# A change to a kernel

A Trainium2 kernel in raw Bass. Each change is traced through the code before it is run; then its result is given, and at the end why.

## The inputs

From the reference program:

~~~python
kernel_name = 'mk_adaln_d2_jaxref_r8_8c1278'
~~~

The reference program's inputs, by name, type and shape:

~~~text
L0_attn_x: float32 [8, 256, 128]
L0_attn_W_dkv: float32 [128, 32]
L0_attn_W_uk: float32 [32, 512]
L0_attn_W_uv: float32 [32, 512]
L0_attn_W_dq: float32 [128, 64]
L0_attn_W_uq: float32 [64, 512]
L0_attn_W_qr: float32 [64, 256]
L0_attn_W_kr: float32 [128, 32]
L0_attn_W_out: float32 [512, 128]
L0_attn_idx_wq: float32 [128, 256]
L0_attn_idx_wk: float32 [128, 64]
L0_attn_idx_w: float32 [4]
L0_attn_raw_delta: float32 [16]
L0_ffn_wqkv: float32 [2, 128, 1536]
L0_ffn_q_scale: float32 [2, 64]
L0_ffn_k_scale: float32 [2, 64]
L0_ffn_wo: float32 [2, 512, 128]
L0_ffn_ln_g: float32 [2, 128]
L0_ffn_ln_b: float32 [2, 128]
L0_ffn_w1: float32 [2, 128, 682]
L0_ffn_b1: float32 [2, 682]
L0_ffn_w2: float32 [2, 341, 128]
L0_ffn_b2: float32 [2, 128]
L0_c: float32 [8, 128]
L0_wmod: float32 [128, 768]
L1_attn_W_qkv: float32 [384, 128]
L1_attn_b_qkv: float32 [384]
L1_attn_W_out: float32 [128, 128]
L1_attn_b_out: float32 [128]
L1_ffn_gate_w: float32 [16, 128]
L1_ffn_expert_bias: float32 [16]
L1_ffn_w_gate: float32 [16, 128, 128]
L1_ffn_w_up: float32 [16, 128, 128]
L1_ffn_w_down: float32 [16, 128, 128]
L1_ffn_shared_gate_w: float32 [128, 128]
L1_ffn_shared_up_w: float32 [128, 128]
L1_ffn_shared_down_w: float32 [128, 128]
L1_c: float32 [8, 128]
L1_wmod: float32 [128, 768]
~~~

## The kernel

This version passes the check below. Parts that the changes do not touch are left out, as marked.

~~~python
import collections
import math
from contextlib import ExitStack
import numpy as np
import concourse.bass as bass
from concourse import mybir
F32 = mybir.dt.float32
BF16 = mybir.dt.bfloat16
U32 = mybir.dt.uint32
ALU = mybir.AluOpType
ACT = mybir.ActivationFunctionType
AX = mybir.AxisListType
P = 128
B, L, D = 8, 256, 128
NS = 2
ROUNDS = B // NS
NT = L // P
H, DH, DR, DC, DQ = 8, 64, 32, 32, 64
IH = 4
LW, RANKS = 64, 32
GT = L - LW
GP = 4
NG = GT // GP
GF = DC + 2 * DR
WIN = 64
HID = 341
HC = [128, 128, 85]
E1, TOPK = 16, 8
H1, D1, HR = 16, 8, 16
WMAX = 192
# ... lines 31 to 42 left out
def shape_constants():
# ... lines 44 to 54 left out
    one = np.ones((DC, RANKS))
# ... lines 56 to 75 left out
    c["mask_w"] = np.where(np.concatenate([ok0, ok1], 1), 0, MASKED).astype(f)
    s0, s1 = np.arange(LW + RANKS)[None, :], np.arange(WMAX)[None, :]
    m0 = np.where(s0 < LW, np.where(s0 <= i - LW, 0, EXCLUDED), np.where(s0 > i, FORWARD, EXCLUDED))
    m0[:LW] = 0
    m1 = np.where(s1 <= i + P - LW, 0, EXCLUDED)
    c["mask_i"] = np.concatenate([m0, m1], 1).astype(f)
# ... lines 82 to 88 stand in the diff
SLOTS = ([("F0", 1.2), ("N0a", 1.2), ("N0b", 2.0), ("F1", 3.5), ("F2", 2.2), ("F3", 2.5), ("F4", 2.8), ("F5", 2.8),
          ("F6", 2.8), ("F7", 2.8), ("F8", 4.0), ("F9", 5.0), ("F10", 4.0),
          ("G0", 2.5), ("G1", 2.6), ("G2", 2.6), ("G3", 3.0), ("G4", 2.6), ("G5", 3.5), ("G6", 3.5), ("G7", 3.0),
          ("A0", 3.0), ("A1", 4.0), ("A2", 4.0), ("A3", 4.0), ("A4", 4.0), ("A5", 2.5), ("A6", 4.0), ("A7", 2.5), ("A8", 2.5),
# ... lines 93 to 151 left out
    "expert_act": ["route_exp", "x_res", "e_silu", "e_silu", "e_silu"] + ["e_tmp", "e_silu", "e_silu"] * 3 + ["e_tmp"],
    "expert_dve": ["comb_ready", "e_hidden"] + ["e_sum", "e_hidden", "e_hidden"] * 4 + ["e_sum"],
# ... lines 154 to 160 stand in the diff
    def __init__(self, sig, s):
        self.sig, self.s, self.r, self.sent = sig, s, 0, collections.Counter()
    def at(self, name, n, r=None):
        r = self.r if r is None else r
        if name in ALONE:
            return self.sig(f"{name}{self.s}"), ALONE[name] * r + n
        group = IN_ORDER[GROUP[name]]
        if n == 0:
            r, n = r - 1, group.count(name)
        places = [i + 1 for i, other in enumerate(group) if other == name]
        return self.sig(f"{GROUP[name]}{self.s}"), len(group) * r + places[n - 1]
    def one(self, name):
        if name in ALONE:
            return self.sig(f"{name}{self.s}"), 1
        group = IN_ORDER[GROUP[name]]
        assert group[self.sent[GROUP[name]] % len(group)] == name, name
        self.sent[GROUP[name]] += 1
        return self.sig(f"{GROUP[name]}{self.s}"), 1
class Steps:
    def __init__(self, eng, sem):
        self.eng, self.sem, self.n = eng, sem, 0
    def mark(self, ins):
        ins.then_inc(self.sem, 1)
        self.n += 1
        return self.n
    def wait(self, n=None):
        self.eng.wait_ge(self.sem, self.n if n is None else n)
    def link(self, ins):
        self.mark(ins)
        self.wait()
ARENA = 12320
class Views:
    def __init__(self, base):
        def part(first, n, rows=P):
            return base[0:rows, first:first + n]
        def three(first, a, n, rows=P):
            return part(first, a * n, rows).rearrange("p (a n) -> p a n", a=a)
        def four(first, a, c, n, rows=P):
# ... lines 199 to 207 stand in the diff
        self.kv_rem = [three(2720 + 192 * i, NT, GF) for i in range(2)]
        self.irel = part(3104, 1024)
        self.q_tmp = [part(3104 + 256 * i, 256) for i in range(4)]
        self.qi = part(4128, 768)
        self.qb = three(4128, H, GF)
        self.cqT = part(4896, L, DQ)
        self.iscore = [part(5152, LW + RANKS), part(5152 + LW + RANKS, WMAX)]
        self.top8 = three(5440, NT, RANKS)
        self.topi = part(5504, NT * RANKS).bitcast(U32).rearrange("p (k n) -> p k n", k=NT)
        self.topb = part(5568, NT * RANKS // 2).bitcast(BF16).rearrange("p (k n) -> p k n", k=NT)
        self.qa = three(5600, H, DC + DR)
        self.gathT = three(3104, NG, DC)
        self.gsc = three(4640, 3, 512)
        self.pdiag = four(4640, NG, GP, H)
# ... lines 222 to 228 stand in the diff
        self.PTa = [part(2176, 768), part(7712, 768)]
        self.kT, self.qT = three(1536, 4, L), three(2560, 4, L)
        self.v = three(3584, 2, 512)
        self.v_mid = three(4608, 4, DH, LW)
        self.own = [part(5120 + 1024 * k, 1024) for k in range(2)]
# ... lines 234 to 254 left out
def program(nc, A, out, idx_scratch, score_scratch):
    ctx = ExitStack()
    with ctx:
# ... lines 258 to 260 left out
        def sig(name):
            if name not in sems:
                sems[name] = ctx.enter_context(nc.semaphore(name))
            return sems[name]
# ... lines 265 to 280 left out
        ident = packed("ident")
        mask_i = packed("mask_i")
        source = packed("source")
        cT = packed("cT")
        w_kv = packed("w_kv")
# ... lines 286 to 292 left out
        ln_gb = packed("ln_gb")
        w1 = weight("w1", [P, 2, 2 * HID], late_loads)
        b1 = packed("b1")
# ... lines 296 to 317 left out
        hot = [hot_ring[:, 0, :], hot_ring[:, 1, :], idxb[:, 0:LW * RANKS], idxb[:, LW * RANKS:2 * LW * RANKS]]
# ... lines 319 to 345 left out
        still = mean_mat[:, :].bitcast(BF16)
# ... lines 347 to 350 left out
        ropeC = sb("ropeC", [P, 6, DR])
        ropeS = sb("ropeS", [P, 6, DR])
# ... lines 353 to 365 left out
        ps = ctx.enter_context(nc.psum_tensor("ps", [P, 8, 512], F32))
        def cols(k):
            return slice(P * k, P * k + P)
        def keys(T):
            return P if T == 0 else WMAX
# ... lines 371 to 382 left out
        def sync_stream(sp, s):
# ... lines 384 to 386 left out
            for r in range(ROUNDS):
                b = NS * r + s
                of.r = r
                for name, _ in SLOTS:
# ... lines 391 to 397 left out
                    if name == "F9":
                        last = before_in_gather(s, r)
                        if last is not None:
                            sp.wait_ge(*Signals(sig, last[0]).at("gather_mm", 12, last[1]))
                        sp.wait_ge(*at("idx_saved", 32))
# ... lines 403 to 406 left out
                    if name in ("G3", "G5", "G7"):
                        n = ("G3", "G5", "G7").index(name)
                        sp.wait_ge(*at("gsc_ready", n + 1))
                        to = score_scratch[s, n, :].rearrange("(m q c) -> q m c", q=4, c=512)
                        for q in range(4):
                            sp.dma_start(to[q], m.gsc[32 * q:32 * q + 32, n, :]).then_inc(sig(f"gsc_saved{s}"), 16)
                    if name in ("G4", "G6", "A0"):
                        n = ("G4", "G6", "A0").index(name)
                        T, p0 = (0, LW) if n == 0 else (1, LW * (n - 1))
                        sp.wait_ge(*at("gsc_saved", 64 * (n + 1)))
                        if n == 0 and r > 0:
                            sp.wait_ge(*at("y_stored", 0))
# ... lines 419 to 432 stand in the diff
                        sp.dma_start(m.x_tok, src).then_inc(sig(f"x_loaded{s}"), 16)
                    if name == "E6":
                        sp.wait_ge(*at("y_ready", 1))
                        sp.dma_start(out[b, :, :].rearrange("(t p) d -> p t d", p=P), m.y).then_inc(sig(f"y_stored{s}"), 16)
                    yield name
        @block.sync
        def _(sp):
            sp.dma_start(delta_row, A["raw_delta"].to_broadcast([P, DR // 2])).then_inc(sig("delta_loaded"), 16)
            sp.dma_start(delta_col, A["delta_col"]).then_inc(sig("delta_loaded"), 16)
            for dst, src in packed_loads:
                sp.dma_start(dst, src).then_inc(sig("packed_loaded"), 16)
            sp.dma_start(mem[0].x_tok, A["x"][0, :, :].rearrange("(t p) d -> p t d", p=P)).then_inc(sig("x_loaded0"), 16)
            sp.dma_start(wmod, A["wmod"]).then_inc(sig("wmod_loaded"), 16)
            for dst, src in absorb_loads:
                sp.dma_start(dst, src).then_inc(sig("absorb_loaded"), 16)
            sp.dma_start(mem[1].x_tok, A["x"][1, :, :].rearrange("(t p) d -> p t d", p=P)).then_inc(sig("x_loaded1"), 16)
            for dst, src in table_rows:
                n = dst.shape[-1] if len(dst.shape) == 2 else dst.shape[1] * dst.shape[2]
                flat = dst if len(dst.shape) == 2 else dst.rearrange("p a n -> p (a n)")
                sp.dma_start(flat, src.to_broadcast([P, n])).then_inc(sig("table_loaded"), 16)
            for dst, src in table_loads:
                sp.dma_start(dst, src).then_inc(sig("table_loaded"), 16)
            for dst, src in late_loads:
                sp.dma_start(dst, src).then_inc(sig("late_loaded"), 16)
# ... lines 457 to 461 left out
        def tensor_stream(pe, s):
# ... lines 463 to 470 left out
            def ln_center(n, src):
                mm(bank[1][:, 0:L], center_mat[:, :], src, start=True, stop=True).then_inc(*one("ln_center"))
# ... lines 473 to 476 left out
            def gather(p):
                n = p // 2
                if p == 0:
                    pe.wait_ge(*at("kv_split", 5))
# ... lines 481 to 484 left out
                if p == 0:
                    keep_busy(bank[0][:, 0:L])
# ... lines 487 to 498 stand in the diff
                keep_busy(bank[2][:, 0:L])
                pe.wait_ge(*at("gath_evac", 4 * n + 4))
                for blk in range(4):
                    for q in range(4):
                        t = 64 * n + 16 * q + 4 * blk
                        c0 = RANKS * (t - 64 * n)
# ... lines 505 to 513 left out
            def att_scores(u):
# ... lines 515 to 518 left out
                else:
                    pe.wait_ge(*at("u_bias", u))
                for i in range(2):
                    for j in range(2):
                        rows_ = slice(DH * j, DH * j + DH)
# ... lines 524 to 526 left out
            def turn_probs(g, u, probs, tail):
# ... lines 528 to 531 left out
                pe.wait_ge(*at("u_prob", 4 * g + u + 1))
# ... lines 533 to 547 left out
            def att_values(u):
                T, PT = u // 2, m.PTa[u % 2]
                values_wait(0, u)
                for h in range(4):
                    lat = m.kvsrc[:, 0, 0:DC] if T == 0 else m.ckv_b
                    last = mm(bank[3][32 * h:32 * h + 32, 0:P], lat, PT[:, cols(h)], start=True, stop=(T == 0))
                if T == 1:
                    for h in range(4):
                        rows_ = slice(64 * (h % 2), 64 * (h % 2) + 64)
# ... lines 557 to 562 stand in the diff
                if u > 0:
                    pe.wait_ge(*at("u_bias", 4 * l + u + 4))
                for i in range(2):
                    for j in range(2):
                        rows_ = slice(DH * j, DH * j + DH)
                        last = mm(bank[j][:, n * i:n * i + n], m.qT[rows_, 2 * half + i, cols(T)],
                                  m.kT[rows_, 2 * half + i, key_cols(T)], start=True, stop=True)
                last.then_inc(*one("u_mm"))
# ... lines 571 to 573 left out
            def win_values(l, u):
# ... lines 575 to 581 left out
                if T == 1:
                    for i in range(2):
                        for j in range(2):
                            h = 4 * half + 2 * i + j
                            rows_ = slice(DH * j, DH * j + DH)
                            mid = m.v_mid[:, h // 2, :] if j == 0 else m.v[rows_, 0, DH * h:DH * h + DH]
                            last = mm(bank[3][rows_, cols(i)], mid, PT[rows_, 512 + P * i:640 + P * i],
                                      start=False, stop=(i == 1))
                last.then_inc(*one("u_pv"))
            def queries_keys(l, k):
                for j in range(2):
                    mm(bank[2 * k + j], m.sh[:, cols(k)], wqkv[:, l, 512 * j:512 * j + 512], start=True, stop=True)\
                        .then_inc(*one("qk_mm"))
            def values(l, c):
                mm(bank[c], m.sh[:, cols(c)], wqkv[:, l, 1024:], start=True, stop=True).then_inc(*one("v_mm"))
            def turn_queries(l, k, to):
                keep_busy(bank[to][:, 0:L])
# ... lines 599 to 627 left out
            def expert_ups(i):
                for j, e in enumerate(experts_of(i)):
                    to = bank[1] if i == 0 else bank[2 + j // 2]
# ... lines 631 to 646 left out
            for r in range(ROUNDS):
# ... lines 648 to 666 left out
                keep_busy(bank[0][:, 0:L])
                pe.wait_ge(*at("ln_out", 1))
# ... lines 669 to 678 stand in the diff
                mm(bank[3][:, 0:L], w_qi[:, P:], m.hT, start=True, stop=True)
                mm(bank[3][0:DQ, L:], w_dq[:, :], m.hT, start=True, stop=True).then_inc(*one("a_proj"))
# ... lines 681 to 683 left out
                for T in range(2):
                    n, c0 = (LW, 0) if T == 0 else (WMAX, P)
                    for i in range(2):
                        for j in range(2):
                            rows_ = slice(DH * j, DH * j + DH)
# ... lines 689 to 695 left out
                mm(bank[3], m.cqT[:, cols(0)], w_q2[:, :], start=True, stop=True).then_inc(*one("q2_mm"))
# ... lines 697 to 705 left out
                mm(bank[3], m.cqT[:, cols(1)], w_q2[:, :], start=True, stop=True).then_inc(*one("q2_mm"))
# ... lines 707 to 723 left out
                for i in range(6):
                    if i < 4:
                        if i == 0:
# ... lines 727 to 732 stand in the diff
                        u = i - 1
                        turn_probs(0, u, m.probs_a[u // 2][:, 4 * (u % 2):4 * (u % 2) + 4, 0:P], m.tail_a[u % 2])
                    yield f"A{i}"
# ... lines 736 to 745 stand in the diff
                last.then_inc(*one("a_out"))
                yield "A6"
                keep_busy(bank[3][:, 0:L])
                pe.wait_ge(*at("pdiag_ready", 1))
                for j in range(NG):
# ... lines 751 to 758 left out
                for h in range(H):
                    for q in range(4):
                        rows_ = slice(32 * q, 32 * q + 32)
# ... lines 762 to 769 left out
                for l in range(2):
                    if r == 0 and l == 0:
                        pe.wait_ge(sig("late_loaded"), 16 * len(late_loads))
                    if l == 0:
                        keep_busy(bank[0][:, 0:L])
                    pe.wait_ge(*at("shifted", 4 * l + 2))
                    queries_keys(l, 0)
                    queries_keys(l, 1)
                    yield f"Q0.{l}"
                    pe.wait_ge(*at("qk_parts", 4 * l + 1))
                    pe.wait_ge(*at("qk_squared", 4 * l + 2))
                    values(l, 0)
# ... lines 782 to 825 left out
                    for c in range(3):
                        n, c0 = HC[c], P * c
                        to = bank[0][:, L * c:L * c + L] if c < 2 else bank[1][0:n, 0:L]
# ... lines 829 to 831 left out
                    for c in range(3):
                        n, c0 = HC[c], P * c
                        to = bank[3][:, L * c:L * c + L] if c < 2 else bank[2][0:n, 0:L]
# ... lines 835 to 861 left out
                for v in range(4):
                    G, T = v // 2, v % 2
# ... lines 864 to 870 left out
                    for j in range(2):
                        for q in range(4):
                            rows_ = slice(32 * q, 32 * q + 32)
# ... lines 874 to 892 left out
                for v in range(4):
# ... lines 894 to 903 left out
                    for j in range(2):
                        for q in range(4):
                            rows_ = slice(32 * q, 32 * q + 32)
# ... lines 907 to 986 left out
        def scalar_stream(act, st, s):
# ... lines 988 to 990 left out
            def copy(dst, src):
                return act.activation(dst, src, ACT.Copy)
# ... lines 993 to 995 left out
            def ln_rstd(n):
# ... lines 997 to 1000 left out
            def split_copy(i, src, n):
                if n > 0:
                    act.wait_ge(*at("kv_split", n))
                copy(m.kv_part[i], src).then_inc(*one("kv_split"))
# ... lines 1005 to 1021 left out
            def queries_out(k):
                act.wait_ge(*at("q_turned", k + 1))
                copy(m.qaT[:, :, cols(k)], bank[0].rearrange("p (i n) -> p i n", i=4)).then_inc(*one("qa_copied"))
                t0, t1, p0 = (0, LW, LW) if k == 0 else (LW, GT, 0)
                for i in range(2):
                    src = bank[1 + i][0:GF, :].rearrange("p (h t) -> p t h", h=4)[:, p0:P, :]
# ... lines 1028 to 1045 left out
            def values_out(l, c):
                act.wait_ge(*at("v_mm", 2 * l + c + 1))
                copy(m.v[:, c, :], bank[c]).then_inc(*one("v_copied"))
            def middle_values_out():
                even = bank[0][LW:P, :].rearrange("p (i j n) -> p i j n", j=2, n=DH)[:, :, 0, :]
                copy(m.v_mid, even).then_inc(*one("v_copied"))
            def rescale(l, k):
# ... lines 1053 to 1055 left out
                act.activation(rs[s][:, k, :], rs[s][:, k, :], ACT.Exp, scale=-0.5, bias=shift_col[:, :]).then_inc(*one("rs_ready"))
            def queries_turned(l, k, at_):
                act.wait_ge(*at("q_turn", 2 * l + k + 1))
                copy(m.qT[:, :, cols(k)], bank[at_].rearrange("p (i n) -> p i n", i=4)).then_inc(*one("q_copied"))
            def keys_turned(l, k, at_):
                act.wait_ge(*at("k_turn", 2 * l + k + 1))
                copy(m.kT[:, :, cols(k)], bank[at_].rearrange("p (i n) -> p i n", i=4)).then_inc(*one("k_copied"))
            for r in range(ROUNDS):
# ... lines 1064 to 1066 left out
                copy(m.xT, bank[0][:, 0:L]).then_inc(*one("xT_copied"))
# ... lines 1068 to 1070 left out
                ln_rstd(0)
                yield "N0b"
# ... lines 1073 to 1079 stand in the diff
                copy(m.qi[:, 512:768], bank[3][:, 0:L]).then_inc(*one("a_copied"))
                act.wait_ge(*at("kr_abs", 1))
                st.link(act.activation(m.kr_abs, m.kr_abs, ACT.Exp, scale=-1.0))
                act.activation(m.kr_abs, m.kr_abs, ACT.Ln, bias=one_col[:, :]).then_inc(*one("kr_log"))
                copy(m.cqT, bank[3][0:DQ, L:]).then_inc(*one("a_copied"))
                yield "F1"
                act.wait_ge(*at("iscore_mm", 1))
                for j in range(2):
# ... lines 1088 to 1094 stand in the diff
                query_parts(0)
                yield "F4"
                split_copy(1, m.kv_rem[0], 2)
# ... lines 1098 to 1110 left out
                        gathered_out(p // 2 - 1)
                    yield f"G{p + 1}"
# ... lines 1113 to 1118 stand in the diff
                        copy(m.oTa[:, u % 2, cols(u // 2)], bank[3][:, 0:P]).then_inc(*one("u_out"))
                    if i < 4:
                        T, half = i // 2, i % 2
                        table(act, LN_AND_EXP)
                        act.wait_ge(*at("u_bias", i + 1))
                        for h in range(4):
                            probs = m.probs_a[T][:, 4 * half + h, :]
                            ins = act.activation(probs, probs, ACT.Exp, bias=nb[s][:, i, h:h + 1], scale=SCALE_A,
                                                 accum_out=ls[s][:, i, h:h + 1])
                        ins.then_inc(*one("u_exp"))
# ... lines 1129 to 1140 stand in the diff
                yield "A7"
                yield "A8"
                ln_square(1)
                yield "N1a"
                ln_rstd(1)
                yield "N1b"
                for l in range(2):
# ... lines 1148 to 1163 left out
                    for i in range(6):
# ... lines 1165 to 1173 left out
                        if i < 4:
# ... lines 1175 to 1177 left out
                            act.wait_ge(*at("u_bias", 4 * l + i + 5))
# ... lines 1179 to 1183 left out
                            ins.then_inc(*one("u_exp"))
# ... lines 1185 to 1187 left out
                    yield f"M0.{l}"
                    ln_square(2 + l)
# ... lines 1190 to 1195 stand in the diff
                        if c != 1:
                            act.wait_ge(*at("f_g", 2 * l + 1 + c // 2))
                        src = bank[0][:, L * c:L * c + L] if c < 2 else bank[1][0:n, 0:L]
                        ins = act.activation(m.gelu[0:n, c, :], src, ACT.Gelu, bias=b1[0:n, l, 1, c:c + 1])
# ... lines 1200 to 1213 left out
                src = bank[3][:, 0:L].rearrange("p (c e j d) -> p c e j d", c=NT, e=8, j=2)
# ... lines 1215 to 1301 left out
        def vector_stream(dve, st, s):
# ... lines 1303 to 1305 left out
            def ln_scaled(n, dst, scale, bias):
                dve.wait_ge(*at("ln_rstd", n + 1))
                st.link(dve.tensor_tensor(dst, bank[1][:, 0:L], m.rstd, ALU.mult))
                dve.tensor_scalar(dst, dst, scale, bias, ALU.mult, ALU.add).then_inc(*one("ln_out"))
# ... lines 1310 to 1314 left out
            def normed(g, u, probs, tail):
# ... lines 1316 to 1319 left out
                ins = dve.tensor_tensor(part, part, bc(rl[s][:, u, :], 2, P), ALU.mult)
                if u >= 2:
                    rest = probs[:, :, P:WMAX] if g == 0 else probs[:, :, 0:first]
                    ins = dve.tensor_tensor(tail.rearrange("p (h n) -> p h n", h=4), rest,
                                            bc(rl[s][:, u, :], 2, WMAX - P), ALU.mult)
                if g == 0:
                    part = probs[:, :, keys(u // 2):]
                    ins = dve.tensor_tensor(part, part, bc(rl[s][:, u, :], 2, RANKS), ALU.mult)
# ... lines 1328 to 1355 left out
            def expert_sum(g):
                if g == 0:
                    dve.wait_ge(*at("e_down", 1))
                    dve.tensor_copy(m.y, bank[2][:, 0:L].rearrange("p (k n) -> p k n", k=NT)).then_inc(*one("e_sum"))
# ... lines 1360 to 1363 left out
                for j in range(2):
                    if j == 1:
                        st.wait()
                    for k in range(NT):
                        e = 4 * g - 4 + j
                        ins = dve.scalar_tensor_tensor(m.y[:, k, :], bank[2][:, 256 * j + P * k:256 * j + P * k + P],
# ... lines 1370 to 1373 left out
            for r in range(ROUNDS):
                of.r = r
                b = NS * r + s
                yield "F0"
                yield "N0a"
# ... lines 1379 to 1400 stand in the diff
                done = [None, None]
                st.mark(dve.tensor_copy(m.iscore[0][:, LW:], mask_i[:, LW:LW + RANKS]))
                for h in range(IH):
                    for T in range(2):
                        n = LW if T == 0 else WMAX
                        first = 512 * (h % 2) + (LW * (h // 2) if T == 0 else P + WMAX * (h // 2))
                        iv = m.iscore[T][:, 0:n]
                        add = mask_i[:, (LW + RANKS) * T:(LW + RANKS) * T + n] if h == 0 else iv
                        if h > 0:
                            st.wait(done[T])
                        ins = dve.scalar_tensor_tensor(iv, m.irel[:, first:first + n], idx_w[:, h:h + 1], add, ALU.mult, ALU.add)
# ... lines 1412 to 1440 left out
                for p in range(6):
                    if p == 0:
# ... lines 1443 to 1445 left out
                        dve.tensor_scalar(hot[3], idxb[:, 2 * piece:], source[:, 1:2], None, ALU.is_equal)\
# ... lines 1447 to 1449 left out
                            dve.wait_ge(*Signals(sig, last[0]).at("gathT_mm", 3, last[1]))
                    if p == 4:
# ... lines 1452 to 1458 stand in the diff
                    yield f"G{p + 1}"
                yield "G7"
                for i in range(6):
                    if 0 < i < 5:
                        T, half = (i - 1) // 2, (i - 1) % 2
                        normed(0, i - 1, m.probs_a[T][:, 4 * half:4 * half + 4, :], m.tail_a[half])
                    if i < 4:
# ... lines 1466 to 1472 left out
                        dve.wait_ge(*at("u_mm", i + 1))
                        maxima(i, n, probs, mask_a_bf[:, P * T:P * T + n], lambda h: mx_gathered[s][:, i, h:h + 1])
                        dve.tensor_scalar(nb[s][:, i, :], mx[s][:, i, :], -SCALE_A, None, ALU.mult).then_inc(*one("u_bias"))
# ... lines 1476 to 1486 left out
                for q in range(4):
                    ins = dve.scalar_tensor_tensor(xl[:, q], bank[q][:, 0:48].rearrange("p (j t) -> p j t", t=GP),
                                                   modT[:, 2, b:b + 1], xl[:, q], ALU.mult, ALU.add)
                ins.then_inc(*one("x_updated"))
                yield "A8"
                yield "N1a"
                modulated(1, m.fT, 4)
# ... lines 1494 to 1499 stand in the diff
                    square_sums(l, 0)
                    rotated(l, 1)
# ... lines 1502 to 1506 left out
                    for i in range(6):
# ... lines 1508 to 1511 left out
                        if i < 4:
                            dve.wait_ge(*at("u_mm", 4 * l + i + 5))
# ... lines 1514 to 1517 left out
                            dve.scalar_tensor_tensor(nb[s][:, i, :], mx[s][:, i, :], -1.0, cqs[s][:, i // 2, 4 * (i % 2):4 * (i % 2) + 4],
                                                     ALU.mult, ALU.mult).then_inc(*one("u_bias"))
# ... lines 1520 to 1522 left out
                    dve.wait_ge(*at("f_o", l + 1))
                    st.link(dve.tensor_tensor(m.fT, bank[0][:, 0:L], m.fT, ALU.add))
# ... lines 1525 to 1532 stand in the diff
                            dve.wait_ge(*at("f_a", 2 * l + 1 + c // 2))
                            dve.wait_ge(*at("f_gelu", 2 * l + 1 + c // 2))
                        src = bank[3][:, L * c:L * c + L] if c < 2 else bank[2][0:n, 0:L]
                        ins = dve.scalar_tensor_tensor(m.hh[0:n, c, :], src, b1[0:n, l, 0, c:c + 1], m.gelu[0:n, c, :],
                                                       ALU.add, ALU.mult)
# ... lines 1538 to 1557 left out
                for v in range(4):
                    G, T = v // 2, v % 2
# ... lines 1560 to 1562 left out
                    for half in range(2):
                        src = ps[:, 4 * s + 2 * half:4 * s + 2 * half + 2, :].rearrange("p q (j n) -> p q j n", j=2)
                        to = mx1[s][:, T, 8 * G + 4 * half:8 * G + 4 * half + 4].rearrange("p (q j) -> p q j", j=2)
                        st.mark(dve.tensor_reduce(to, src, AX.X, ALU.max))
                    st.wait()
                    to = m.mneg[:, T, G, :].rearrange("p (h n) -> p h n", n=HR)[:, :, D1]
# ... lines 1569 to 1571 left out
                for G in range(2):
                    for j in range(2):
                        to = m.q_own[:, G, j, :]
                        ins = dve.scalar_tensor_tensor(to, bank[0][:, L * G:L * G + L], own_head[:, j:j + 1], to, ALU.mult, ALU.add)
# ... lines 1576 to 1622 left out
        def _(dve):
# ... lines 1624 to 1679 left out
            def other_tables():
# ... lines 1681 to 1685 left out
                for l in range(2):
                    for T in range(2):
                        ins = dve.tensor_tensor(xtab[:, l, T, :], xpos[:, T, :], qk_scale[:, l, :], ALU.mult)
# ... lines 1689 to 1701 left out
        def pool_stream(pool, st, s):
# ... lines 1703 to 1705 left out
            def rope(k):
# ... lines 1707 to 1712 left out
                for i, dsts in ((0, (m.qa[:, :, DC:],)), (1, (m.qb[:, :, DC:2 * DC], m.qb[:, :, 2 * DC:]))):
# ... lines 1714 to 1717 left out
                    for dst in dsts:
                        ins = pool.tensor_tensor(dst, v8(q_c), v8(q_s), ALU.add)
# ... lines 1720 to 1722 left out
            def added(l, k):
                for j in range(2):
                    own, turned = m.own[k][:, 512 * j:512 * j + 512], m.turned[k][:, 512 * j:512 * j + 512]
                    pool.wait_ge(*at("qk_parts", 4 * l + 2 * k + j + 1))
                    ins = pool.tensor_tensor(own, own, turned, ALU.add)
# ... lines 1728 to 1731 left out
            def refined(l, k):
# ... lines 1733 to 1738 left out
                pool.tensor_scalar(cqs[s][:, k, :], g[:, 0:H], 8.0, None, ALU.mult).then_inc(*one("rs_final"))
            def normed_keys(l, k):
                own = m.own[k][:, 512:].rearrange("p (h n) -> p h n", h=H)
                pool.tensor_tensor(own, own, bc(rs[s][:, k, H:], 2, DH), ALU.mult).then_inc(*one("k_ready"))
            for r in range(ROUNDS):
                of.r = r
# ... lines 1745 to 1751 stand in the diff
                pool.tensor_tensor(m.kv_rem[1], m.kv_rem[0], m.kv_part[1], ALU.subtract).then_inc(*one("kv_split"))
                yield "F5"
                yield "F6"
                yield "F7"
                rope(1)
# ... lines 1757 to 1763 left out
                pool.memset(m.probs_a[0][0:LW, :, P:], MASKED).then_inc(*one("late_masked"))
                for i in range(8):
                    yield f"G{i}"
                for i in range(6):
                    if i == 5:
                        pool.wait_ge(*at("gsc_saved", 192))
                        pool.memset(m.pdiag, 0.0).then_inc(*one("pdiag_zero"))
# ... lines 1771 to 1833 left out
def lay_out(a):
# ... lines 1835 to 1852 left out
    qs, ks = n["L0_ffn_q_scale"], n["L0_ffn_k_scale"]
# ... lines 1854 to 1867 left out
    bias = n["L1_attn_b_qkv"].reshape(H1, 3, D1)
# ... lines 1869 to 1903 left out
~~~

## The check

Each version is built for the chip and then run in the instruction-level simulator with its race detector on. The run must end, and the outputs must be finite and agree with the reference within bounds. A version can fail by a data race, a semaphore race, a deadlock, NaN or inf, wrong values, a read of memory that it has not written, or a refusal by the build. The simulator fills memory that was never written with NaN and refuses most reads of bytes that still belong to an earlier tile.

## Change 1, to the kernel above

~~~diff
--- before.py
+++ after.py
@@ -82,7 +82,7 @@
     c["own_head"] = (np.arange(P)[:, None] // HR % 2 == np.arange(2)[None, :]).astype(f)
     row = np.arange(P)
     c["sum_rows"] = ((row[:, None] % HR == D1) & (row[:, None] // HR == row[None, :] // HR)).astype(f)
-    c["source"] = (np.arange(P)[:, None] + np.array([[0, P]])).astype(f)
+    c["source"] = np.stack([np.arange(P), P + np.arange(P) % LW], 1).astype(f)
     return c
 LAYER = [("Q0", 3.5), ("Q1", 4.0), ("Q2", 3.5), ("Q3", 4.0), ("Q4", 2.5),
          ("W0", 2.5), ("W1", 3.3), ("W2", 3.3), ("W3", 3.5), ("W4", 3.0), ("W5", 2.0), ("M0", 2.2)]
@@ -154,7 +154,7 @@
 }
 GROUP = {name: group for group, names in IN_ORDER.items() for name in names}
 ALONE = {"x_loaded": 16, "kv_split": 5, "q_ready": 2, "idx_saved": 32, "idx_part0": 16, "idx_part1": 16, "idx_part2": 16, "gsc_saved": 192, "gsc_back0": 64,
-         "gsc_back1": 128, "xg_loaded": 192, "ln_out": 6, "u_mm": 12, "u_bias": 12, "u_exp": 12, "u_prob": 12,
+         "gsc_back1": 128, "ln_out": 6, "u_mm": 12, "u_bias": 12, "u_exp": 12, "u_prob": 12,
          "u_turned": 18, "u_pt_act": 12, "u_pt_dve": 6, "u_pv": 12, "u_out": 12, "x_own": 2, "e_pool": 4, "y_ready": 1,
          "y_stored": 16}
 class Signals:
@@ -199,9 +199,9 @@
             return part(first, a * c * n, rows).rearrange("p (a c n) -> p a c n", a=a, c=c)
         self.xT, self.fT, self.sh = (part(L * i, L) for i in range(3))
         self.sq, self.rstd, self.hT = (part(L * i, L) for i in range(3, 6))
-        self.kvsrc = three(1536, NT, GF)
-        self.ckv_b, self.ckv_c = part(1728, DC), part(1760, DC)
-        self.kr_abs, self.kr_raw = three(1792, NT, DR), three(1856, NT, DR)
+        self.kvsrc = three(1536, NT + 1, GF)
+        self.ckv_b, self.ckv_c = part(1824, DC), part(1856, DC)
+        self.kr_abs, self.kr_raw = three(11552, NT + 1, DR), three(11648, NT + 1, DR)
         self.kaT = part(1920, L)
         self.ka = four(2176, NT, 2, DC + DR)
         self.kv_part = [part(2432 + 96 * i, 96).bitcast(BF16).rearrange("p (k n) -> p k n", k=NT) for i in range(3)]
@@ -222,7 +222,6 @@
         self.qaT = three(6176, 4, L)
         self.qbT = three(7200, GT, H, GF)
         self.oTa = three(7200, 2, L)
-        self.xg = three(768, 3, P)
         self.og = four(1152, 12, GP, H)
         self.probs_a = [three(8736, H, P + RANKS), three(10016, H, WMAX + RANKS)]
         self.tail_a = [part(1152, 256), part(8480, 256)]
@@ -419,14 +418,6 @@
                         for t in range(GP):
                             own = score_scratch[s, n, :].rearrange("(t h g u r) -> t u g h r", t=GP, h=H, g=16, u=GP)
                             sp.dma_start(m.probs_a[T][p0 + t:p0 + LW:GP, :, keys(T):], own[t, t]).then_inc(sig(f"gsc_back{T}{s}"), 16)
-                    if name in ("A2", "A4"):
-                        T = (0, 1)[name == "A4"]
-                        sp.wait_ge(*at("u_prob", 2 * T + 2))
-                        for n in ([0] if T == 0 else [1, 2]):
-                            p0 = LW if n == 0 else LW * (n - 1)
-                            for t in range(GP):
-                                src = m.probs_a[T][p0 + t:p0 + LW:GP, :, keys(T):]
-                                sp.dma_start(m.xg[:, n, RANKS * t:RANKS * t + RANKS], src).then_inc(sig(f"xg_loaded{s}"), 16)
                     if name == "E0" and r + 1 < ROUNDS:
                         sp.wait_ge(*at("x_pv", 2))
                         src = A["x"][b + NS, :, :].rearrange("(t p) d -> p t d", p=P)
@@ -487,12 +478,18 @@
                 pe.wait_ge(*at("hot_ready", n + 1))
                 for g in (2 * p, 2 * p + 1):
                     part = slice(512 * (g % 4), 512 * (g % 4) + 512)
-                    terms = [(m.kv_part[i][:, 0, :], hot[n][:, part]) for i in range(3)]
-                    if n == 2:
-                        terms += [(m.kv_part[i][:, 1, :], hot[3][:, part]) for i in range(3)]
-                    for i, (l_, r_) in enumerate(terms):
-                        last = mm(bank[g % 2][0:GF, :], l_, r_, start=(i == 0), stop=(i == len(terms) - 1))
-                    last.then_inc(*one("gather_mm"))
+                    for i in range(3):
+                        last = mm(bank[g % 2][0:GF, :], m.kv_part[i][:, 0, :], hot[n][:, part], start=(i == 0), stop=(n < 2 and i == 2))
+                    if n < 2:
+                        last.then_inc(*one("gather_mm"))
+                if n == 2:
+                    for i in range(3):
+                        for g in (2 * p, 2 * p + 1):
+                            part = slice(512 * (g % 4), 512 * (g % 4) + 512)
+                            rows_ = slice(64 * (g % 2), 64 * (g % 2) + 64)
+                            last = mm(bank[g % 2][0:GF, :], m.kv_part[i][rows_, 1, :], hot[3][rows_, part], start=False, stop=(i == 2))
+                            if i == 2:
+                                last.then_inc(*one("gather_mm"))
             def gathered_scores(n):
                 if n > 0:
                     pe.wait_ge(*at("gsc_ready", n))
@@ -557,6 +554,15 @@
                         last = mm(bank[3][32 * h:32 * h + 32, 0:P], m.ckv_c[rows_, :], PT[rows_, 512 + P * (h // 2):640 + P * (h // 2)],
                                   start=False, stop=True)
                 last.then_inc(*one("u_pv"))
+            def turn_gathered():
+                pe.wait_ge(*at("u_prob", 4))
+                for h in range(H):
+                    for T in range(2):
+                        rows_, to, n = (slice(LW, P), 0, 16) if T == 0 else (slice(0, P), 16, 32)
+                        for t in range(GP):
+                            last = mm(bank[1][RANKS * t:RANKS * t + RANKS, NG * h + to:NG * h + to + n],
+                                      m.probs_a[T][rows_, h, keys(T):], ident[rows_, rows_.start + t::GP], start=True, stop=True)
+                last.then_inc(*one("xg_turned"))
             def win_scores(l, u):
                 T, half = u // 2, u % 2
                 n = keys(T)
@@ -669,10 +675,12 @@
                 mm(bank[0][:, 0:L], w_ki[:, :], m.hT, start=True, stop=True)
                 mm(bank[0][:, L:], w_qi[:, 0:P], m.hT, start=True, stop=True).then_inc(*one("a_proj"))
                 for k in range(NT):
-                    mm(bank[2][:, 64 * k:64 * k + 64], m.hT[:, cols(k)], w_kv[:, :], start=True, stop=True)
-                mm(bank[2][:, 128:160], m.hT[:, LW:LW + P], w_kv[:, 0:DC], start=True, stop=True)
+                    mm(bank[2][:, 128 * k:128 * k + 64], m.hT[:, cols(k)], w_kv[:, :], start=True, stop=True)
+                mm(bank[2][:, 192:224], m.hT[:, LW:LW + P], w_kv[:, 0:DC], start=True, stop=True)
                 for j in range(2):
-                    last = mm(bank[2][LW * j:LW * j + LW, 160:192], m.hT[:, L - LW:], w_kv[:, 0:DC], start=True, stop=True)
+                    rows_ = slice(LW * j, LW * j + LW)
+                    mm(bank[2][rows_, 64:128], m.hT[:, P:P + LW], w_kv[:, :], start=True, stop=True)
+                    last = mm(bank[2][rows_, 224:256], m.hT[:, L - LW:], w_kv[:, 0:DC], start=True, stop=True)
                 last.then_inc(*one("kv_proj"))
                 if r > 0:
                     pe.wait_ge(*at("e_tmp", 0))
@@ -727,6 +735,8 @@
                             pe.wait_ge(*at("gathT_ready", 3))
                             pe.wait_ge(*at("gsc_ready", 3))
                         att_scores(i)
+                    if i == 5:
+                        turn_gathered()
                     if i >= 2:
                         att_values(i - 2)
                     if 0 < i < 5:
@@ -736,10 +746,6 @@
                 if r == 0:
                     pe.wait_ge(sig("w_vo4_set"), 1)
                 keep_busy(bank[2][:, 0:L])
-                pe.wait_ge(*at("xg_loaded", 192))
-                for n in range(3):
-                    last = pe.transpose(bank[2][:, cols(n)], m.xg[:, n, :], ident[:, :])
-                last.then_inc(*one("xg_turned"))
                 pe.wait_ge(*at("u_out", 4))
                 for i in range(2):
                     last = mm(bank[0][:, L:], w_vo4[:, i, :], m.oTa[:, i, :], start=(i == 0), stop=(i == 1))
@@ -1073,7 +1079,7 @@
                 act.wait_ge(*at("a_proj", 1))
                 copy(m.qi[:, 0:512], bank[0]).then_inc(*one("a_copied"))
                 act.wait_ge(*at("kv_proj", 1))
-                rope = bank[2][:, 0:P].rearrange("p (k n) -> p k n", k=NT)[:, :, DC:]
+                rope = bank[2][:, 0:192].rearrange("p (k n) -> p k n", k=NT + 1)[:, :, DC:]
                 act.activation(m.kr_abs, rope, ACT.Abs).then_inc(*one("kr_abs"))
                 table(act, LN_AND_EXP)
                 act.wait_ge(*at("a_proj", 2))
@@ -1088,7 +1094,7 @@
                     act.activation(m.irel[:, 512 * j:512 * j + 512], bank[j], ACT.Relu).then_inc(*one("irel"))
                 yield "F2"
                 act.wait_ge(*at("kvsrc_ready", 1))
-                split_copy(0, m.kvsrc, 0)
+                split_copy(0, m.kvsrc[:, 0:2, :], 0)
                 yield "F3"
                 act.wait_ge(*at("ka_turned", 1))
                 copy(m.kaT, bank[2][:, 0:L]).then_inc(*one("ka_copied"))
@@ -1113,6 +1119,13 @@
                 gathered_out(2)
                 yield "G7"
                 for i in range(6):
+                    if i == 5:
+                        act.wait_ge(*at("xg_turned", 1))
+                        act.wait_ge(*at("pdiag_zero", 1))
+                        for t in range(GP):
+                            part = slice(RANKS * t, RANKS * t + RANKS)
+                            ins = copy(m.pdiag[part, :, t, :], bank[1][part, 0:H * NG].rearrange("p (h j) -> p j h", j=NG))
+                        ins.then_inc(*one("pdiag_ready"))
                     if i >= 2:
                         u = i - 2
                         act.wait_ge(*at("u_pv", u + 1))
@@ -1129,12 +1142,6 @@
                     if 0 < i < 5:
                         turned_out(0, i - 1, m.PTa[(i - 1) % 2])
                     yield f"A{i}"
-                act.wait_ge(*at("xg_turned", 1))
-                act.wait_ge(*at("pdiag_zero", 1))
-                for t in range(GP):
-                    part = slice(RANKS * t, RANKS * t + RANKS)
-                    ins = copy(m.pdiag[part, :, t, :], bank[2][part, 0:3 * P].rearrange("p (j h) -> p j h", h=H))
-                ins.then_inc(*one("pdiag_ready"))
                 yield "A6"
                 act.wait_ge(*at("og_mm", 1))
                 copy(m.og, bank[3][:, 0:3 * P].rearrange("p (j t h) -> p j t h", t=GP, h=H)).then_inc(*one("og_ready"))
@@ -1190,6 +1197,8 @@
                     yield f"N{2 + l}a"
                     ln_rstd(2 + l)
                     yield f"N{2 + l}b"
+                    if r == 0 and l == 0:
+                        act.wait_ge(sig("b1_set"), 2)
                     table(act, ACT.Gelu)
                     for c in range(3):
                         n = HC[c]
@@ -1379,22 +1388,23 @@
                 modulated(0, m.hT, 1)
                 yield "N0b"
                 dve.wait_ge(*at("kr_abs", 1))
-                kv = bank[2][:, 0:P].rearrange("p (k n) -> p k n", k=NT)
+                kv = bank[2][:, 0:192].rearrange("p (k n) -> p k n", k=NT + 1)
                 dve.tensor_copy(m.kr_raw, kv[:, :, DC:])
                 dve.tensor_copy(m.kvsrc[:, :, 0:DC], kv[:, :, 0:DC])
-                dve.tensor_copy(m.ckv_b, bank[2][:, 128:160])
-                st.link(dve.tensor_copy(m.ckv_c, bank[2][:, 160:192]))
+                dve.tensor_copy(m.ckv_b, bank[2][:, 192:224])
+                st.link(dve.tensor_copy(m.ckv_c, bank[2][:, 224:256]))
                 yield "F1"
                 dve.wait_ge(*at("kr_log", 1))
                 st.link(dve.scalar_tensor_tensor(m.kvsrc[:, :, DC:2 * DC], m.kr_raw, 0.0, m.kr_abs, ALU.max, ALU.add))
                 dve.tensor_scalar(m.kvsrc[:, :, 64:80], m.kvsrc[:, :, 48:64], -1.0, None, ALU.mult)
                 dve.tensor_copy(m.kvsrc[:, :, 80:96], m.kvsrc[:, :, 32:48]).then_inc(*one("kvsrc_ready"))
                 dve.wait_ge(*at("kvsrc_ready", 1))
-                st.mark(dve.tensor_tensor(m.kr_raw, m.kvsrc[:, :, 32:64], ropeC[:, 4:6, :], ALU.mult))
-                st.link(dve.tensor_tensor(m.kr_abs, m.kvsrc[:, :, 64:96], ropeS[:, 4:6, :], ALU.mult))
+                own, kc, ks = m.kvsrc[:, 0::2, :], m.kr_raw[:, 0:NT, :], m.kr_abs[:, 0:NT, :]
+                st.mark(dve.tensor_tensor(kc, own[:, :, 32:64], ropeC[:, 4:6, :], ALU.mult))
+                st.link(dve.tensor_tensor(ks, own[:, :, 64:96], ropeS[:, 4:6, :], ALU.mult))
                 for j in range(2):
-                    dve.tensor_copy(m.ka[:, :, j, 0:DC], m.kvsrc[:, :, 0:DC])
-                    ins = dve.tensor_tensor(m.ka[:, :, j, DC:], m.kr_raw, m.kr_abs, ALU.add)
+                    dve.tensor_copy(m.ka[:, :, j, 0:DC], own[:, :, 0:DC])
+                    ins = dve.tensor_tensor(m.ka[:, :, j, DC:], kc, ks, ALU.add)
                 ins.then_inc(*one("ka_ready"))
                 yield "F2"
                 dve.wait_ge(*at("irel", 2))
@@ -1452,7 +1462,7 @@
                         dve.wait_ge(*at("gathT_mm", 1))
                     for g in (2 * p, 2 * p + 1):
                         c0 = 512 * (g % 4)
-                        dve.wait_ge(*at("gather_mm", g + 1))
+                        dve.wait_ge(*at("gather_mm", g + 1 if p < 4 else 2 * p + 2))
                         dve.tensor_tensor(gath[:, g // 4 % 2, c0:c0 + 512].rearrange("p (t r) -> p t r", r=RANKS),
                                           bank[g % 2][0:GF, :].rearrange("p (t r) -> p t r", r=RANKS),
                                           bc(rank_tab[:, :], 1, 16), ALU.mult).then_inc(*one("gath_evac"))
@@ -1494,6 +1504,12 @@
                 dve.wait_ge(*at("ln_out", 2))
                 shift()
                 yield "N1b"
+                if (r, s) == (0, 0):
+                    dve.wait_ge(sig("b1_mm"), 1)
+                    bias = bank[3][:, 0:12].rearrange("p (l i c) -> p l i c", l=2, i=2)
+                    dve.tensor_tensor(b1[:, :, :, 0:2], b1[:, :, :, 0:2], bias[:, :, :, 0:2], ALU.add).then_inc(sig("b1_set"), 1)
+                    dve.tensor_tensor(b1[0:HC[2], :, :, 2:3], b1[0:HC[2], :, :, 2:3], bias[0:HC[2], :, :, 2:3], ALU.add)\
+                       .then_inc(sig("b1_set"), 1)
                 for l in range(2):
                     rotated(l, 0)
                     yield f"Q0.{l}"
@@ -1525,8 +1541,12 @@
                     shift()
                     yield f"M0.{l}"
                     yield f"N{2 + l}a"
-                    ln_scaled(2 + l, m.hT, ln_gb[:, l, 0:1], ln_gb[:, l, 1:2])
+                    dve.wait_ge(*at("ln_rstd", 3 + l))
+                    dve.scalar_tensor_tensor(m.hT, bank[1][:, 0:L], ln_gb[:, l, 0:1], m.rstd, ALU.mult, ALU.mult)\
+                       .then_inc(*one("ln_out"))
                     yield f"N{2 + l}b"
+                    if r == 0 and l == 0:
+                        dve.wait_ge(sig("b1_set"), 2)
                     for c in range(3):
                         n = HC[c]
                         if c != 1:
@@ -1745,7 +1765,7 @@
                 for name in ("F0", "N0a", "N0b", "F1", "F2", "F3"):
                     yield name
                 pool.wait_ge(*at("kv_split", 1))
-                pool.tensor_tensor(m.kv_rem[0], m.kvsrc, m.kv_part[0], ALU.subtract).then_inc(*one("kv_split"))
+                pool.tensor_tensor(m.kv_rem[0], m.kvsrc[:, 0:2, :], m.kv_part[0], ALU.subtract).then_inc(*one("kv_split"))
                 rope(0)
                 yield "F4"
                 pool.wait_ge(*at("kv_split", 3))
~~~

### Trace

1. Hunks in order.
- `source`: column 1 becomes `P + arange % 64`.
- `ALONE`: `xg_loaded` goes.
- `Views`: `kvsrc` gets three slots at 1536; `ckv_b`/`ckv_c` move to 1824/1856; `kr_abs`/`kr_raw` move to 11552/11648; `xg` goes.
- SP: the A2/A4 loads of `xg` go.
- PE `gather`: n == 2 splits into full-row and half-row matmuls in banks 0 and 1.
- PE `turn_gathered`: new, bank 1, `xg_turned`.
- PE projection: bank 2 layout now 0:256.
- PE A5: calls `turn_gathered`; the later transposes and the `xg_loaded` wait go.
- ACT: the rope view widens; `split_copy` takes slots 0:2; the `pdiag` copy moves to i == 5 and reads bank 1; a `b1_set` wait arrives before Gelu.
- DVE: bank 2 views, `own` slices, `gather_mm` wait count, a new `b1` block at N1b, `ln_out` without its bias, a `b1_set` wait.
- Pool: `kv_rem[0]` from slots 0:2.

2. Space. `kvsrc` is 3*96 = 288 words, 1536..1824; `ckv_b` ends at 1856, `ckv_c` at 1888, below `kaT` at 1920. `kr_abs` is 96 words, 11552..11648, and `kr_raw` ends at 11744. `probs_a[1]` is 10016 + 8*224 = 11808, so the two lie inside it. Does a `probs_a[1]` write land while they live? Their last reader is the DVE add before `ka_ready`. The first printed write of `probs_a[1]` is the gather-back DMA at G6, behind `gsc_saved`, hence after the gathers built from this same DVE stream's later work. Views that the expert phase puts there are in left-out lines.

3. Projection. k = 0 writes columns 0:64, k = 1 writes 128:192, the doubled tokens 128..191 go to 64:128 on partitions 0:64 and 64:128, then 192:224 and 224:256. The DVE view `bank[2][:, 0:192]` with k = 3 gives exactly these slots. Each `start=True` clears bits, not data, as the Trainium skill's PSUM page says, and nothing accumulates here. `own = kvsrc[:, 0::2, :]` picks slots 0 and 2, tokens 0..127 and 128..255, two slots against `ropeC[:, 4:6, :]`. Shapes agree.

4. Gather. p = 0: n = 0, g = 0, 1, three matmuls each, stop at i = 2, one increment each. p = 3: the same with n = 1, g = 6, 7. p = 5: n = 2, g = 10, 11. The full-row terms open banks 0 and 1 without stop, then for i = 0..2 g = 10 uses rows 0:64 into bank 0 and g = 11 rows 64:128 into bank 1. Can one half miss a key? `iscore[1]` has 192 columns, so indices stop at 191; both halves of `source` column 1 hold 128..191, and both halves of `kv_part` slot 1 hold those tokens. No key is lost or counted twice. The two row tiles write different banks, so the row-tile collision does not arise. Increments total 12; DVE waits 10 at p = 4 and 12 at p = 5, both reachable before that DVE trip.

5. `turn_gathered`. T = 0: lhsT `[64, 32]` on rows 64:128, rhs `ident[64:128, 64+t::4]`, 16 columns. T = 1: lhsT `[128, 32]`, rhs 32 columns. h = 7, T = 1 ends at 48*7 + 16 + 32 = 384 columns, inside the bank. Outputs start at partitions 0, 32, 64, 96. ACT reads `(h j)` with j = 48, the same order. Is bank 1 free? `u_prob` 4 comes from DVE at i = 4, after its i = 3 maxima of the score banks, and scores stop at i = 3. Where `turn_probs` puts its tail is left out. Columns 384:512 of each score bank are too few for 256 tail columns, which leaves no printed reason to place it in bank 1.

6. Cycle at A5? ACT at i = 5 waits `xg_turned`, which PE issues before `att_values(3)`, needing only `u_prob` 4. It also waits `pdiag_zero`, and Pool needs only `gsc_saved` 192, issued by G7. PE's wait on `pdiag_ready` stands in A6. No cycle. The following `ln_center` write of bank 1 comes after that wait. Removing the SP block drops no other increment, since no printed wait on `xg_loaded` remains, and its name left `ALONE`.

7. The `b1` block. DVE of slot 0, round 0, at N1b: `dve.wait_ge(sig("b1_mm"), 1)`, then `bias = bank[3][:, 0:12]` added into `b1`. Who increments `b1_mm`, and who writes those 12 columns? They must hold w1 transposed times `ln_gb[:, l, 1:2]`, a matrix product and so PE's work. The tensor-stream hunks are gather, `turn_gathered`, the projection, the A5 call and the A6 removal. None has a matmul on `w1` and `ln_gb`, nor a `then_inc(sig("b1_mm"), 1)`.

8. Could a changed PE line hide? The hunk at 736 opens with offset +10 and drops four lines, giving +6; the next hunk is 1073 to 1079, again +6. So no line was added between. The unchanged code used `ln_scaled(2 + l, m.hT, ln_gb[:, l, 0:1], ln_gb[:, l, 1:2])`, applying the bias itself, so it had no use for such a product or signal. No printed line of it names `b1_mm`. A producer in left-out unchanged lines would have had no printed purpose there.

9. Consequence. `sig` creates the semaphore on first use, so the build accepts the name. It stays 0. DVE stops in slot 0's N1b before `rotated(0, 0)`, so `qk_parts` and the remaining DVE signals never come. PE then stops at `pe.wait_ge(*at("qk_parts", 4 * l + 1))`; Pool's `added` stops on the same signal. ACT's `b1_set` wait for 2 is also out of reach. Both slots share the engines' queues, so slot 1 stalls as well.

10. The remaining changes: `scalar_tensor_tensor(m.hT, bank[1], gain, m.rstd, mult, mult)` has one PSUM tensor and is legal; its `ln_out` count stays one. Pool's subtraction uses matching `[P, 2, 96]` operands, all in SBUF.

11. Weighing. The gather, projection and transposition rewrites hold on the printed lines. Reuse of 11552..11744 across rounds is open but possible only. The wait on `b1_mm` with no printed increment is met in round 0 on every schedule. The forecast is that the run stops there with the engines waiting for ever.

Verdict before the run: it deadlocks (chance of passing: 8 in 100).

### Result

The version deadlocked.

~~~text
DeadlockException: Deadlock detected!
simulate(): machine quiescent with 24 timeline(s) still parked — deadlock:
  core 0 I-1155: parked on SemWait { wait: SyncWait { sync_type: semaphore, id: 168, ant_name: Some("qkv_dve0"), wait_mode: sem_ge_imm, wait_value: Some(1), wait_reg: None }, receive_overhead_ns: 12 }
  core 0 I-12460: parked on SemWait { wait: SyncWait { sync_type: semaphore, id: 213, ant_name: Some("b1_mm"), wait_mode: sem_ge_imm, wait_value: Some(1), wait_reg: None }, receive_overhead_ns: 7 }
  core 0 I-138: parked on SemWait { wait: SyncWait { sync_type: semaphore, id: 123, ant_name: Some("gather_act1"), wait_mode: sem_ge_imm, wait_value: Some(3), wait_reg: None }, receive_overhead_ns: 0 }
  core 0 I-16531: parked on SemWait { wait: SyncWait { sync_type: semaphore, id: 168, ant_name: Some("qkv_dve0"), wait_mode: sem_ge_imm, wait_value: Some(1), wait_reg: None }, receive_overhead_ns: 35 }
  core 0 I-9137: parked on SemWait { wait: SyncWait { sync_type: semaphore, id: 168, ant_name: Some("qkv_dve0"), wait_mode: sem_ge_imm, wait_value: Some(1), wait_reg: None }, receive_overhead_ns: 8 }
[cut]
~~~

## Trying a fix

Steps 7 to 9 found this fault. I-12460, parked on `b1_mm` >= 1, is the DVE wait; the waits on `qkv_dve0` and `gather_act1` follow from it. PE must supply twelve `w1` by `ln_gb` columns, and hold bank 3 until `b1_set` reaches 2.

~~~diff
--- before.py
+++ after.py
@@ -780,5 +780,16 @@
                         keep_busy(bank[0][:, 0:L])
                     pe.wait_ge(*at("shifted", 4 * l + 2))
+                    if (r, s, l) == (0, 0, 0):
+                        pe.wait_ge(sig("packed_loaded"), 16 * len(packed_loads))
+                        for layer in range(2):
+                            for i in range(2):
+                                for c in range(3):
+                                    n, c0, col = HC[c], HID * i + P * c, 6 * layer + 3 * i + c
+                                    last = mm(bank[3][0:n, col:col + 1], w1[:, layer, c0:c0 + n], ln_gb[:, layer, 1:2],
+                                              start=True, stop=True)
+                        last.then_inc(sig("b1_mm"), 1)
                     queries_keys(l, 0)
+                    if (r, s, l) == (0, 0, 0):
+                        pe.wait_ge(sig("b1_set"), 2)
                     queries_keys(l, 1)
                     yield f"Q0.{l}"
~~~

DVE sends `shifted` before it waits for `b1_mm`, so PE reaches the twelve products without a cycle. They fill every column and row that the two adds read, and the second wait keeps `queries_keys(0, 1)` off bank 3. The column order of `w1`, value half first, is likely but rests on left-out lines; its dtype does too. Races in the rewritten attention that the deadlock hid, in slot 1 and in later rounds, are the other risk. Passing is more likely than not. Chance of passing: 73 in 100.

The patched version passed the check.

The simulator run confirms that PE's increment ends the deadlock and that, with its products, the outputs stay within bounds; the patched version was not run on a chip. The patch cures the fault and keeps the whole change. The half order and dtype of `w1`, and `shifted` coming before the wait on `b1_mm`, were guesses at left-out lines. The `packed_loaded` wait may be more order than needed.

## Why change 1 failed

A wait needs an increment that reaches its value, and `sig` creates the semaphore even for a name that nothing increments. Before the change, `ln_scaled` applied the bias itself, so no product from PE was awaited. The rule comes from the message and the code. The Trainium skill's page on debugging hangs lists unsatisfiable semaphore waits as a cause of hangs, so a chip would hang too (not run).

The trace in hindsight. The forecast was right. Step 7 decided it, asking "Who increments `b1_mm`" and finding no tensor-stream hunk that does. Step 8's offsets recount correctly (746 - 736 = 10, less 4 is 6; 1079 - 1073 = 6), but it inferred the content of left-out lines; the message settles that the count was not reached.

Step 6 is false where it says the wait on `pdiag_ready` "stands in A6": it follows `yield "A6"`, in A7's stretch. Step 9 is false in "stops in slot 0's N1b": the wait follows `yield "N1b"`, in the stretch of `Q0.0`. Steps 1 and 7 place the block "at N1b" by the same slip. None of these changes the finding.

Step 5 guessed at the left-out placement in `turn_probs`. The patched version keeps `turn_gathered` and the moved views and passes, which settles steps 2 and 5 for the simulator only.

To carry over. When a change adds a wait on a new semaphore name, find its increment, on whichever engine's instruction or DMA it stands, and the writer of the data read behind it. A helper that creates semaphores on first use gives no error for a name that nothing increments.
